# Two graph layers: softmax-weighted neighbour sums, then edge-aware multi-head attention

A Trainium2 kernel in raw Bass, and a series of changes to it. Each change is traced through the code, then its result is given.

The kernel takes the edges in 416 groups of up to four 128-edge tiles, gathers the source rows with indirect DMAs, and sums them per destination by matmuls against one-hot matrices. Each group's sums are added into a 64-column window of a ring, `sums0` in the first layer and `sums1` in the second; the ring has 2048 columns and 64 more past its end, which `fold_ring` and `fold_ring1` add back to its start. Finished chunks of up to 512 nodes leave the ring for normalisation, for the query, key and value tables between the layers, and for the output after the second. A one-element `flag` computed from the inputs selects either this path or an ordered path that handles one edge at a time. Each engine runs its own instruction stream, and counted semaphores order the accesses between engines and between dependent instructions of one engine.

## The inputs

The reference program's inputs, by name, type and shape:

~~~text
x: float32 [12500, 96]
src: int32 [212500]
dst: int32 [212500]
edge_attr_96: float32 [212500, 96]
L0_gnn_W: float32 [96, 96]
L0_gnn_b: float32 [96]
L1_gnn_Wq: float32 [96, 96]
L1_gnn_bq: float32 [96]
L1_gnn_Wk: float32 [96, 96]
L1_gnn_bk: float32 [96]
L1_gnn_We: float32 [96, 96]
L1_gnn_be: float32 [96]
L1_gnn_Wv: float32 [96, 96]
L1_gnn_bv: float32 [96]
~~~

## The kernel

This version passes the check below. Parts that the changes do not touch are left out, as marked.

~~~python
from contextlib import ExitStack
import concourse.bass as bass
from concourse import mybir
from concourse.alu_op_type import AluOpType as ALU
FP32 = mybir.dt.float32
I32 = mybir.dt.int32
ACT = mybir.ActivationFunctionType
AX = mybir.AxisListType
DVE_ENGINE = mybir.EngineType.DVE
PE_ENGINE = mybir.EngineType.PE
POOL_ENGINE = mybir.EngineType.Pool
ACT_ENGINE = mybir.EngineType.Activation
SP_ENGINE = mybir.EngineType.SP
P = 128
NODES, EDGES, D, HEADS = 12500, 212500, 96, 8
HD = D // HEADS
NT = -(-NODES // P)
ET = -(-EDGES // P)
G = 4
NG = -(-ET // G)
TAIL_ROWS = -(-(EDGES - (ET - 1) * P) // 32) * 32
WIN = 64
CT = 4
CN = CT * P
NC = -(-NT // CT)
PER = -(-(CN * EDGES) // (NODES * G * P))
LAG = 4
RINGC = 4
RN = RINGC * CN
SW = RN + WIN
R0 = 8
R1 = 6
RO = 4
RE = 4
QA = 3
XP = 7
XN = NT * P // XP
W1 = D + HEADS
TINY = 1e-37
LIMIT = 64.0
EPS_MSG, EPS_LN, EPS_Z, CLIP = 1e-7, 1e-5, 1e-6, 5.0
def tiles_of_group(g):
    return min(G, ET - g * G)
def tiles_of_chunk(c):
    return min(CT, NT - c * CT)
def last_group(c):
    return min(PER * (c + 1) + LAG, NG - 1)
def build(nc, x, x_t, src_pt, dst_pt, first, ids, edge_t, w0, wqkv, we, out):
    ctx = ExitStack()
    with ctx:
        def sb(name, shape, dt=FP32):
            return ctx.enter_context(nc.sbuf_tensor(name, shape, dt))
        def ps(name, shape, dt=FP32):
            return ctx.enter_context(nc.psum_tensor(name, shape, dt))
        def sem(name):
            return ctx.enter_context(nc.semaphore(name))
        query = nc.dram_tensor("query", (NT * P + P, D), FP32, kind="Internal").ap()
        key_value = nc.dram_tensor("key_value", (NT * P, 2 * D), FP32, kind="Internal").ap()
        state0 = nc.dram_tensor("state0", (NT * P, 3 * D), FP32, kind="Internal").ap()
        state1 = nc.dram_tensor("state1", (NT * P, W1), FP32, kind="Internal").ap()
        projection = nc.dram_tensor("projection", (P, D), FP32, kind="Internal").ap()
# ... lines 62 to 137 left out
        s_wi = sem("s_wi")
        s_row = [sem(f"s_row{r}") for r in range(R0)]
        s_relu = sem("s_relu")
        s_exp = sem("s_exp")
# ... lines 142 to 208 left out
        s_proj = sem("s_proj")
        s_pcp = sem("s_pcp")
        s_pst = sem("s_pst")
        why = "first nodes of the groups are node numbers, and the ring's columns are below its length"
        def irregular(engine, kind):
            engine.wait_ge(s_flag, 1)
            return nc.values_load_multi_w_load_instructions(
                flag[0:1, 0:1], engines=[kind], min_val=0, max_val=1,
                skip_runtime_bounds_check_because="it is 0 or 1")[1][0]
        def group_values(kind, table, g, top):
            n = min(4, NG - g)
            return nc.values_load_multi_w_load_instructions(
                table[0:1, g:g + n], engines=[kind], min_val=0, max_val=top,
                skip_runtime_bounds_check_because=why)[1]
        def ring(c):
            return (c % RINGC) * CN
        block = ctx.enter_context(nc.Block())
        @block.sync
        def _(sp):
            def store_tables(c):
                b, n = c % 2, tiles_of_chunk(c)
                sp.wait_ge(s_ev, c * CT + n)
                lo, hi = c * CN, c * CN + n * P
                sp.dma_start(query[lo:hi, :].rearrange("(k p) c -> p k c", p=P),
                             qkv[:, b, 0:n, 0:D]).then_inc(s_kvw[b], 16)
                sp.dma_start(key_value[lo:hi, :].rearrange("(k p) c -> p k c", p=P),
                             qkv[:, b, 0:n, D:3 * D]).then_inc(s_kvw[b], 16)
            def store_out(c):
                b, n = c % 2, tiles_of_chunk(c)
                sp.wait_ge(s_y2, c + 1)
                sp.dma_start(out[:, c * CT:c * CT + n, :], outs[:, b, 0:n, :]).then_inc(s_out[b], 16)
            def tables_written():
                for b in range(2):
                    sp.wait_ge(s_kvw[b], 32 * ((NC + 1 - b) // 2))
            sp.dma_start(src_i[:, 0:R0 * G], src_pt[:, 0:R0 * G]).then_inc(s_src[0], 16)
            sp.dma_start(dst_i[:, :], dst_pt).then_inc(s_dst, 16)
            sp.dma_start(base[:, :], first.to_broadcast([P, NG])).then_inc(s_dst, 16)
            sp.dma_start(src_i[:, R0 * G:NG * G], src_pt[:, R0 * G:NG * G]).then_inc(s_src[1], 16)
            for b in range(XP):
                sp.dma_start(xt[:, b * XN:(b + 1) * XN], x_t[:, b * XN:(b + 1) * XN]).then_inc(s_x[b], 16)
# ... lines 249 to 253 left out
            def edge_by_edge(gathers, s_edge, s_loaded, s_done, s_stored, state, new_state, before_tile=None):
                with sp.Fori(0, NG) as g:
                    for k in range(G):
                        t = g * G + k
                        sp.dma_start(e_ids, ids[bass.ds(t, 1), :]).then_inc(s_edge, 16)
                        sp.wait_ge(s_edge, g * (16 * G) + 16 * (k + 1))
                        sp.nop(nofuse=True)
                        if before_tile:
                            before_tile(g, k)
                        with sp.Fori(0, P) as u:
                            src, dst = (nc.values_load_multi_w_load_instructions(
                                e_ids[0:1, bass.ds(u + lo, 1)], engines=[SP_ENGINE], min_val=0, max_val=NT * P - 1,
                                skip_runtime_bounds_check_because="ids are node numbers")[1][0] for lo in (0, P))
                            rows_of = {"src": src, "dst": dst, "edge": u}
                            for to, table, which in gathers:
                                sp.dma_start(to, table[bass.ds(rows_of[which], 1), :]).then_inc(s_loaded, 16)
                            sp.wait_ge(s_done, g * (G * P) + u + (k * P + 1))
                            sp.nop(nofuse=True)
                            sp.dma_start(state[bass.ds(dst, 1), :], new_state).then_inc(s_stored, 16)
                            sp.wait_ge(s_stored, g * (16 * G * P) + u * 16 + (k * 16 * P + 16))
                            sp.nop(nofuse=True)
            with sp.If(1 - irregular(sp, SP_ENGINE)):
                def load_edges(g):
                    r, n = g % RE, tiles_of_group(g)
                    if g >= RE:
                        sp.wait_ge(s_ee, g - RE + 1)
                    sp.dma_start(ea[0:D, r, 0:n, :], edge_t[g].rearrange("c (k e) -> c k e", e=P)[:, 0:n, :]
                                 ).then_inc(s_ea[r], 16)
                def load_queries(g, node):
                    r = g % RE
                    if g >= RE:
                        sp.wait_ge(s_qe, g - RE + 1)
                    for half in range(2):
                        sp.dma_start(qw[half * WIN:(half + 1) * WIN, r, half * D:(half + 1) * D],
                                     query[bass.ds(node, WIN), :]).then_inc(s_qw[r], 16)
                for g in range(RE):
                    load_edges(g)
# ... lines 291 to 309 left out
            with sp.If(irregular(sp, SP_ENGINE)):
                flat0 = state0.rearrange("(k p) c -> p k c", p=P)
                flat1 = state1.rearrange("(k p) c -> p k c", p=P)
                sp.dma_start(flat0, zeros[:, :].unsqueeze(1).to_broadcast([P, NT, 3 * D])).then_inc(s_prep, 16)
                sp.dma_start(flat1, zeros[:, 0:W1].unsqueeze(1).to_broadcast([P, NT, W1])).then_inc(s_prep, 16)
                sp.wait_ge(s_prep, 32)
                edge_by_edge([(e_row[:, 0:D], x, "src"), (e_state, state0, "dst")], s_eids, s_load, s_new,
                             s_store, state0, e_state)
                for c in range(NC):
                    lo, n = c * CN, tiles_of_chunk(c) * P
                    if c >= RINGC:
                        sp.wait_ge(s_zero, c - RINGC + 2)
                    for j in range(2):
                        with nc.allow_non_contiguous_dma(reason="the ordered path turns its rows over"):
                            sp.dma_start(sums0[:, j, ring(c):ring(c) + n],
                                         state0[lo:lo + n, (j + 1) * D:(j + 2) * D].rearrange("n c -> c n")
                                         ).then_inc(s_back0, 16)
                    store_tables(c)
                tables_written()
                def project(g, k):
                    sp.dma_start(ea[0:D, 0, 0, :], edge_t[bass.ds(g, 1)].rearrange("a c n -> (a c) n")
                                 [:, k * P:(k + 1) * P]).then_inc(s_tin1, 16)
                    sp.wait_ge(s_pcp, g * G + (k + 1))
                    sp.nop(nofuse=True)
                    sp.dma_start(projection, prod[:, 0, 0, :]).then_inc(s_pst, 16)
                    sp.wait_ge(s_pst, g * (16 * G) + 16 * (k + 1))
                    sp.nop(nofuse=True)
                edge_by_edge([(e_row, key_value, "src"), (e_query, query, "dst"), (e_state[:, 0:W1], state1, "dst"),
                              (e_proj, projection, "edge")], s_eids1, s_load1, s_new1, s_store1, state1,
                             e_state[:, 0:W1], project)
                for c in range(NC):
                    lo, n = c * CN, tiles_of_chunk(c) * P
                    if c >= RINGC:
                        sp.wait_ge(s_zero1, c - RINGC + 2)
                    with nc.allow_non_contiguous_dma(reason="the ordered path turns its rows over"):
                        sp.dma_start(sums1[:, ring(c):ring(c) + n],
                                     state1[lo:lo + n, :].rearrange("n c -> c n")).then_inc(s_back1, 16)
                    store_out(c)
                sp.nop(nofuse=True)
            for b in range(2):
                sp.wait_ge(s_out[b], 16 * ((NC + 1 - b) // 2))
        @block.gpsimd
        def _(pool):
            pool.iota(iota_i[:, :], pattern=[[1, WIN]], base=0, channel_multiplier=0).then_inc(s_const, 1)
            pool.memset(ident[:, :], 1.0).then_inc(s_const, 1)
            pool.wait_ge(s_const, 2)
# ... lines 356 to 359 left out
            def gather(g, r, to, table, s):
                for u in range(tiles_of_group(g)):
                    n = TAIL_ROWS if g * G + u == ET - 1 else P
                    pool.indirect_dma_start(
                        out=to[0:n, r, u, :], out_offset=None, in_=table,
                        in_offset=bass.IndirectOffsetOnAxis(ap=src_i[0:n, g * G + u:g * G + u + 1], axis=0)
                    ).then_inc(s, 16)
            pool.wait_ge(s_src[0], 16)
            for g in range(R0):
                gather(g, g, xr, x, s_row[g])
            pool.wait_ge(s_src[1], 16)
            with pool.If(1 - irregular(pool, POOL_ENGINE)):
                for g in range(R0, NG):
                    pool.wait_ge(s_relu, g - R0 + 1)
                    gather(g, g % R0, xr, x, s_row[g % R0])
                for b in range(2):
                    pool.wait_ge(s_kvw[b], 32 * ((NC + 1 - b) // 2))
                for g in range(NG):
                    if g >= R1:
                        pool.wait_ge(s_vals, g - R1 + 1)
                    gather(g, g % R1, rows, key_value, s_row1[g % R1])
                pool.nop(nofuse=True)
        @block.tensor
        def _(pe):
# ... lines 384 to 396 left out
            def nodes_out(c):
                pe.wait_ge(s_msg, c + 1)
                if c:
                    pe.wait_ge(s_norm, c)
                for u in range(tiles_of_chunk(c)):
                    k = c * CT + u
                    nc.tensor.matmul(ps_y[:, u, :], mt[:, u * P:(u + 1) * P], w0_sb[:, :], start=True, stop=False)
                    last = nc.tensor.matmul(ps_y[:, u, :], xt[:, k * P:(k + 1) * P], wi_sb[:, :],
                                            start=False, stop=True)
                last.then_inc(s_y, 1)
            def turn_nodes(c):
                pe.wait_ge(s_norm, c + 1)
                if c:
                    pe.wait_ge(s_x1t, c)
                for u in range(tiles_of_chunk(c)):
                    last = nc.tensor.transpose(ps_xt[:, u * P:(u + 1) * P], x1[:, c * CT + u, :], ident[:, :])
                last.then_inc(s_xtr, 1)
            def project_nodes(c):
                pe.wait_ge(s_x1t, c + 1)
                for u in range(tiles_of_chunk(c)):
                    k = c * CT + u
                    if k >= 2:
                        pe.wait_ge(s_ev, k - 1)
                    nc.tensor.matmul(ps_qkv[k % 2], x1t[:, u * P:(u + 1) * P], wqkv_sb[:, :],
                                     start=True, stop=True).then_inc(s_qkv, 1)
            def turn_sums(c, n_added):
                pe.wait_ge(s_add1, n_added)
                if c and c % RINGC == 0:
                    pe.wait_ge(s_fold1, c // RINGC)
                if c:
                    pe.wait_ge(s_quot, c)
                for u in range(tiles_of_chunk(c)):
                    lo = ring(c) + u * P
                    last = nc.tensor.transpose(ps_z[:, u, :], sums1[:, lo:lo + P], ident[0:W1, 0:W1])
                last.then_inc(s_z, 1)
            with pe.If(1 - irregular(pe, PE_ENGINE)):
# ... lines 433 to 446 left out
                def node_stages(at):
                    for c in range(NC):
                        if last_group(c) + 1 == at:
                            nodes_out(c)
                        if last_group(c) + 5 == at:
                            turn_nodes(c)
                        if last_group(c) + 6 == at:
                            project_nodes(c)
# ... lines 455 to 463 left out
                def edge_products(g):
                    b, r = g % 2, g % RE
                    pe.wait_ge(s_ea[r], 16 * (g // RE + 1))
                    if g >= 2:
                        pe.wait_ge(s_pe, g - 1)
                    for u in range(tiles_of_group(g)):
                        last = nc.tensor.matmul(ps_e[b][:, u * D:(u + 1) * D], ea[:, r, u, :], we_sb[:, :],
                                                start=True, stop=True)
                    last.then_inc(s_ee, 1)
                def query_rows(g):
                    b, r = g % 2, g % RE
                    pe.wait_ge(s_oht, g + 1)
                    pe.wait_ge(s_qw[r], 32 * (g // RE + 1))
                    if g >= 2:
                        pe.wait_ge(s_pk, g - 1)
                    for j in range(2):
                        last = nc.tensor.matmul(ps_q[b][:, 2 * j * D:2 * (j + 1) * D], onehot_t[:, b, j, :],
                                                qw[:, r, :], start=True, stop=True)
                    last.then_inc(s_qe, 1)
                def turn_onehot(g):
                    pe.wait_ge(s_oh1, g + 1)
                    if g:
                        pe.wait_ge(s_oht, g)
                    for j in range(2):
                        last = nc.tensor.transpose(
                            ps_t[:, j * P:(j + 1) * P],
                            onehot[:, g % RO, 2 * j:2 * j + 2, :].rearrange("p a b -> p (a b)"), ident[:, :])
                    last.then_inc(s_tr1, 1)
                def sum_values(g):
                    b, n = g % 2, tiles_of_group(g)
                    pe.wait_ge(s_vals, g + 1)
                    if g >= 2:
                        pe.wait_ge(s_add1, g - 1)
                    for u in range(n):
                        last = nc.tensor.matmul(ps_sum1[b], vals[:, b, u, :], onehot[:, g % RO, u, :],
                                                start=u == 0, stop=u == n - 1)
                    last.then_inc(s_sum1, 1)
                turn_onehot(0)
                edge_products(0)
                query_rows(0)
                turn_onehot(1)
                for g in range(NG + 1):
                    if g + 1 < NG:
                        edge_products(g + 1)
                        query_rows(g + 1)
                    if g + 2 < NG:
                        turn_onehot(g + 2)
                    if g:
                        sum_values(g - 1)
                    for c in range(NC):
                        if last_group(c) + 3 == g:
                            turn_sums(c, last_group(c) + 1)
                for c in range(NC):
                    if last_group(c) + 3 > NG:
                        turn_sums(c, last_group(c) + 1)
                pe.nop(nofuse=True)
            with pe.If(irregular(pe, PE_ENGINE)):
                for c in range(NC):
                    nodes_out(c)
                    turn_nodes(c)
                    project_nodes(c)
                with pe.Fori(0, NG * G) as t:
                    pe.wait_ge(s_tin1, t * 16 + 16)
                    nc.tensor.matmul(ps_e[0][:, 0:D], ea[:, 0, 0, :], we_sb[:, :], start=True,
                                     stop=True).then_inc(s_proj, 1)
                for c in range(NC):
                    pe.wait_ge(s_back1, 16 * (c + 1))
                    turn_sums(c, 0)
                pe.nop(nofuse=True)
        @block.scalar
        def _(act):
            def root(c):
                n = tiles_of_chunk(c)
                act.wait_ge(s_var, c + 1)
                if c:
                    act.wait_ge(s_norm, c)
                nc.scalar.activation(std[:, 0:n], inv[:, 0:n], ACT.Sqrt).then_inc(s_std, 1)
            def copy_turned(c):
                n = tiles_of_chunk(c) * P
                act.wait_ge(s_xtr, c + 1)
                if c:
                    act.wait_ge(s_qkv, c * CT)
                nc.scalar.copy(x1t[0:D, 0:n], ps_xt[:, 0:n]).then_inc(s_x1t, 1)
            def copy_projected(c):
                if c >= 2:
                    act.wait_ge(s_kvw[c % 2], 32 * (c // 2))
                for u in range(tiles_of_chunk(c)):
                    k = c * CT + u
                    act.wait_ge(s_qkv, k + 1)
                    nc.scalar.copy(qkv[:, c % 2, u, :], ps_qkv[k % 2]).then_inc(s_ev, 1)
            def root1(c):
                n = tiles_of_chunk(c)
                act.wait_ge(s_var1, c + 1)
                nc.scalar.activation(std[:, 0:n], inv[:, 0:n], ACT.Sqrt).then_inc(s_std1, 1)
            with act.If(1 - irregular(act, ACT_ENGINE)):
                def relu_rows(g):
                    b, r, n = g % 2, g % R0, tiles_of_group(g)
                    act.wait_ge(s_row[r], 16 * G * (g // R0) + 16 * n)
                    if g >= 2:
                        act.wait_ge(s_p, g - 1)
                    nc.scalar.activation(relu[:, b, 0:n, :], xr[:, r, 0:n, :], ACT.Relu).then_inc(s_relu, 1)
                def exp_rows(g):
                    b, n = g % 2, tiles_of_group(g)
                    act.wait_ge(s_relu, g + 1)
                    if g >= 2:
                        act.wait_ge(s_sum, g - 1)
                    nc.scalar.activation(ex[:, b, 0:n, 0:D], relu[:, b, 0:n, :], ACT.Exp,
                                         bias=gneg[:, :]).then_inc(s_exp, 1)
                def node_stages(at):
                    for c in range(NC):
                        if last_group(c) + 2 == at:
                            root(c)
                        if last_group(c) + 5 == at:
                            copy_turned(c)
                        if last_group(c) + 6 == at:
                            copy_projected(c)
                act.wait_ge(s_gneg, 1)
                relu_rows(0)
                for g in range(NG):
# ... lines 583 to 588 left out
                def copy_onehot(g):
                    act.wait_ge(s_tr1, g + 1)
                    if g >= 2:
                        act.wait_ge(s_qe, g - 1)
                    nc.scalar.copy(onehot_t[:, g % 2, :, :].rearrange("p a b -> p (a b)"), ps_t).then_inc(s_oht, 1)
                def exp_scores(g):
                    b, n = g % 2, tiles_of_group(g)
                    act.wait_ge(s_clip, g + 1)
                    if g >= 2:
                        act.wait_ge(s_sum1, g - 1)
                    nc.scalar.activation(vals[:, b, 0:n, D:W1], score[:, b, 0:n, :], ACT.Exp).then_inc(s_exp1, 1)
                copy_onehot(0)
                copy_onehot(1)
                for g in range(NG):
                    if g + 2 < NG:
                        copy_onehot(g + 2)
                    exp_scores(g)
                    for c in range(NC):
                        if last_group(c) + 6 == g:
                            root1(c)
                for c in range(NC):
                    if last_group(c) + 6 >= NG:
                        root1(c)
                act.nop(nofuse=True)
            with act.If(irregular(act, ACT_ENGINE)):
                with act.Fori(0, NG * G * P) as n:
                    act.wait_ge(s_diff, n + 1)
                    nc.scalar.activation(e_diff, e_diff, ACT.Exp).then_inc(s_eexp, 1)
                for c in range(NC):
                    root(c)
                    copy_turned(c)
                    copy_projected(c)
                with act.Fori(0, NG * G) as t:
                    act.wait_ge(s_proj, t + 1)
                    nc.scalar.copy(prod[:, 0, 0, :], ps_e[0][:, 0:D]).then_inc(s_pcp, 1)
                    with act.Fori(0, P) as u:
                        act.wait_ge(s_clip1, t * P + u + 1)
                        nc.scalar.activation(e_prod[:, 0:HEADS], e_prod[:, 0:HEADS], ACT.Exp).then_inc(s_eexp1, 1)
                for c in range(NC):
                    root1(c)
                act.nop(nofuse=True)
        @block.vector
        def _(dve):
            chain = [0]
            def link(ins):
                chain[0] += 1
                ins.then_inc(s_dve, 1)
                dve.wait_ge(s_dve, chain[0])
            V = nc.vector
            V.memset(zeros[:, :], 0.0)
            V.memset(ones[:, :], 1.0)
            V.memset(ea[D:D + 1, :, :, :], 1.0)
            V.memset(mt[D:D + 1, :], 1.0)
            V.memset(x1t[D:D + 1, :], 1.0)
            V.memset(qw[:, :, :], 0.0)
            V.memset(both[:, :], 0.0)
            V.memset(onehot[:, :, :, :], 0.0).then_inc(s_init, 1)
            V.memset(sums0[:, :, :], 0.0).then_inc(s_zero, 1)
            V.memset(sums1[:, :], 0.0).then_inc(s_zero1, 1)
            dve.wait_ge(s_const, 4)
            V.tensor_copy(iota_w[:, :], iota_i[:, :])
            dve.wait_ge(s_dst, 32)
            first_node = base[:, :].unsqueeze(2).to_broadcast([P, NG, G])
            V.tensor_scalar(slot[:, :], base[0:1, :], RN - 1, None, ALU.bitwise_and)
            shift = PER - 1 - LAG
            V.tensor_tensor(ahead[:, :], base[:, :], done_to[:, shift:shift + NG], ALU.subtract)
            link(V.tensor_tensor(rel[:, :, :], dst_i[:, :].rearrange("p (g k) -> p g k", k=G), first_node,
                                 ALU.subtract))
            V.tensor_reduce(lim[:, 0:1], rel[:, :, :], AX.XY, ALU.max)
            V.tensor_reduce(lim[:, 1:2], rel[:, :, :], AX.XY, ALU.min)
            V.tensor_reduce(lim[:, 2:3], ahead[:, :], AX.X, ALU.max)
            link(V.tensor_reduce(lim[:, 3:4], ahead[:, :], AX.X, ALU.min))
            V.tensor_scalar(lim[:, 0:1], lim[:, 0:1], float(WIN - 1), None, ALU.is_gt)
            V.tensor_scalar(lim[:, 1:2], lim[:, 1:2], 0.0, None, ALU.is_lt)
            V.tensor_scalar(lim[:, 2:3], lim[:, 2:3], float(RN - WIN), None, ALU.is_gt)
            link(V.tensor_scalar(lim[:, 3:4], lim[:, 3:4], 0.0, None, ALU.is_lt))
            dve.wait_ge(s_init, 1)
            V.tensor_reduce(both[:, 1:2], lim[:, :], AX.X, ALU.max).then_inc(s_both, 1)
            def make_onehot(g, s):
                n = tiles_of_group(g)
                V.tensor_tensor(onehot[:, g % RO, 0:n, :], iota_w[:, :].unsqueeze(1).to_broadcast([P, n, WIN]),
                                rel[:, g, 0:n].unsqueeze(2).to_broadcast([P, n, WIN]), ALU.is_equal).then_inc(s, 1)
            for b in range(XP):
                dve.wait_ge(s_x[b], 16)
                last = V.tensor_reduce(xmax[0:D, b:b + 1], xt[:, b * XN:(b + 1) * XN], AX.X, ALU.max)
            link(last)
            V.tensor_reduce(both[0:D, 0:1], xmax[0:D, :], AX.X, ALU.max).then_inc(s_both, 1)
            dve.wait_ge(s_w, 48)
            V.tensor_scalar(wqkv_sb[:, 0:D], wqkv_sb[:, 0:D], float(HD) ** -0.5, None, ALU.mult).then_inc(s_wi, 1)
            V.tensor_tensor(wi_sb[:, :], w0_sb[0:D, :], ident[0:D, 0:D], ALU.add).then_inc(s_wi, 1)
            dve.wait_ge(s_flat, 1)
            link(V.tensor_reduce(top1[:, 0:2], ps_misc[0:1, 0:2 * P].rearrange("p (a b) -> p a b", b=P), AX.X, ALU.max))
            V.tensor_scalar(top1[:, 2:3], top1[:, 0:1], 0.0, -1.0, ALU.max, ALU.mult).then_inc(s_top, 1)
            link(V.tensor_scalar(top1[:, 3:4], top1[:, 0:1], LIMIT, None, ALU.is_gt))
            V.tensor_tensor(flag[:, :], top1[:, 3:4], top1[:, 1:2], ALU.max).then_inc(s_flag, 1)
            dve.wait_ge(s_spread, 1)
            V.tensor_copy(gneg[:, :], ps_misc[:, 2 * P:2 * P + 1]).then_inc(s_gneg, 1)
            def messages(c):
                o, n = ring(c), tiles_of_chunk(c) * P
                if c:
                    dve.wait_ge(s_y, c)
                V.tensor_scalar(mt[0:D, 0:n], sums0[:, 0, o:o + n], TINY, None, ALU.max).then_inc(s_ma, 1)
                dve.wait_ge(s_ma, 2 * c + 1)
                V.reciprocal(mt[0:D, 0:n], mt[0:D, 0:n]).then_inc(s_ma, 1)
                dve.wait_ge(s_ma, 2 * c + 2)
                V.tensor_tensor(mt[0:D, 0:n], mt[0:D, 0:n], sums0[:, 1, o:o + n], ALU.mult).then_inc(s_msg, 1)
                dve.wait_ge(s_msg, c + 1)
                V.memset(sums0[:, :, o:o + n], 0.0).then_inc(s_zero, 1)
            def node_stats(c):
                n = tiles_of_chunk(c)
# ... lines 699 to 706 left out
                dve.wait_ge(s_ag, c + 1)
                V.tensor_scalar(inv[:, 0:n], mv[:, 0:n, 1], EPS_LN, None, ALU.add).then_inc(s_ve, 1)
                dve.wait_ge(s_ve, c + 1)
                V.reciprocal(inv[:, 0:n], inv[:, 0:n]).then_inc(s_var, 1)
            def node_norm(c):
                dve.wait_ge(s_std, c + 1)
                for u in range(tiles_of_chunk(c)):
                    last = V.tensor_scalar(x1[:, c * CT + u, :], ps_y[:, u, :], mv[:, u, 0:1], std[:, u:u + 1],
                                           ALU.subtract, ALU.mult)
                last.then_inc(s_norm, 1)
            def quotients(c):
                n = tiles_of_chunk(c)
                o = ring(c)
                dve.wait_ge(s_z, c + 1)
                V.memset(sums1[:, o:o + n * P], 0.0).then_inc(s_zero1, 1)
                V.tensor_scalar(zr[:, 0:n, :], ps_z[:, 0:n, D:W1], EPS_Z, None, ALU.add).then_inc(s_zr, 1)
                dve.wait_ge(s_zr, 2 * c + 1)
                V.reciprocal(zr[:, 0:n, :], zr[:, 0:n, :]).then_inc(s_zr, 1)
# ... lines 725 to 728 left out
                dve.wait_ge(s_quot, c + 1)
                V.tensor_tensor(ys[:, 0:n, :], ys[:, 0:n, :], x1[:, c * CT:c * CT + n, :], ALU.add).then_inc(s_res, 1)
            def out_stats(c):
                n = tiles_of_chunk(c)
# ... lines 733 to 740 left out
                dve.wait_ge(s_ag1, c + 1)
                V.tensor_scalar(inv[:, 0:n], mv[:, 0:n, 1], EPS_LN, None, ALU.add).then_inc(s_ve1, 1)
                dve.wait_ge(s_ve1, c + 1)
                V.reciprocal(inv[:, 0:n], inv[:, 0:n]).then_inc(s_var1, 1)
            def out_norm(c):
                dve.wait_ge(s_std1, c + 1)
                if c >= 2:
                    dve.wait_ge(s_out[c % 2], 16 * (c // 2))
                for u in range(tiles_of_chunk(c)):
                    last = V.tensor_scalar(outs[:, c % 2, u, :], ys[:, u, :], mv[:, u, 0:1], std[:, u:u + 1],
                                           ALU.subtract, ALU.mult)
                last.then_inc(s_y2, 1)
            with dve.If(1 - irregular(dve, DVE_ENGINE)):
                def weigh_rows(g):
                    b, n = g % 2, tiles_of_group(g)
                    dve.wait_ge(s_exp, g + 1)
                    V.scalar_tensor_tensor(out=ex[:, b, 0:n, D:2 * D], in0=relu[:, b, 0:n, :], scalar=EPS_MSG,
                                           in1=ex[:, b, 0:n, 0:D], op0=ALU.add, op1=ALU.mult).then_inc(s_p, 1)
                def add_rows(g, at):
                    dve.wait_ge(s_sum, g + 1)
                    if g:
                        dve.wait_ge(s_add, g)
                    else:
                        dve.wait_ge(s_zero, 1)
                    acc = sums0[:, :, bass.ds(at, WIN)]
                    V.tensor_tensor(acc, acc, ps_sum0[g % 2], ALU.add).then_inc(s_add, 1)
                def fold_ring(c):
                    dve.wait_ge(s_add, last_group(c) + 1)
                    link(V.tensor_tensor(sums0[:, :, 0:WIN], sums0[:, :, 0:WIN], sums0[:, :, RN:SW], ALU.add))
                    link(V.memset(sums0[:, :, RN:SW], 0.0))
                def node_stages(at):
                    for c in range(NC):
                        if last_group(c) == at:
                            if c and c % RINGC == 0:
                                fold_ring(c)
                            dve.wait_ge(s_add, at + 1)
                            messages(c)
                        if last_group(c) + 2 == at:
                            node_stats(c)
                        if last_group(c) + 4 == at:
                            node_norm(c)
                make_onehot(0, s_oh)
                make_onehot(1, s_oh)
                for g in range(NG + 1):
                    if g < NG:
                        weigh_rows(g)
                    if g + 2 < NG:
                        if g >= 2:
                            dve.wait_ge(s_sum, g - 1)
                        make_onehot(g + 2, s_oh)
                    if g:
                        if (g - 1) % 4 == 0:
                            cols = group_values(DVE_ENGINE, slot, g - 1, RN - 1)
                        add_rows(g - 1, cols[(g - 1) % 4])
                        node_stages(g - 1)
                for at in range(NG, NG + 5):
                    node_stages(at)
                def key_products(g):
                    b, r, n = g % 2, g % R1, tiles_of_group(g)
                    dve.wait_ge(s_row1[r], 16 * G * (g // R1) + 16 * n)
                    dve.wait_ge(s_qe, g + 1)
                    V.tensor_tensor(prod[:, b, 0:n, :], rows[:, r, 0:n, 0:D],
                                    ps_q[b][:, 0:n * D].rearrange("p (a b) -> p a b", b=D), ALU.mult).then_inc(s_pk, 1)
                def weigh_values(g):
                    b, r, n = g % 2, g % R1, tiles_of_group(g)
                    dve.wait_ge(s_exp1, g + 1)
                    V.tensor_tensor(vals[:, b, 0:n, 0:D].rearrange("p a (h d) -> p a h d", d=HD),
                                    rows[:, r, 0:n, D:2 * D].rearrange("p a (h d) -> p a h d", d=HD),
                                    vals[:, b, 0:n, D:W1].unsqueeze(3).to_broadcast([P, n, HEADS, HD]),
                                    ALU.mult).then_inc(s_vals, 1)
                def edge_scores(g):
                    b, n = g % 2, tiles_of_group(g)
                    dve.wait_ge(s_pk, g + 1)
                    V.tensor_tensor(prod[:, b, 0:n, :], prod[:, b, 0:n, :],
                                    ps_e[b][:, 0:n * D].rearrange("p (a b) -> p a b", b=D), ALU.mult).then_inc(s_pe, 1)
                def add_values(g, at):
                    dve.wait_ge(s_sum1, g + 1)
                    if g:
                        dve.wait_ge(s_add1, g)
                    else:
                        dve.wait_ge(s_zero1, 1)
                    acc = sums1[:, bass.ds(at, WIN)]
                    V.tensor_tensor(acc, acc, ps_sum1[g % 2], ALU.add).then_inc(s_add1, 1)
                def head_sums(g):
                    b, n = g % 2, tiles_of_group(g)
                    dve.wait_ge(s_pe, g + 1)
                    V.tensor_reduce(score[:, b, 0:n, :], prod[:, b, 0:n, :].rearrange("p a (h d) -> p a h d", d=HD),
                                    AX.X, ALU.add).then_inc(s_red, 1)
                def clip_scores(g):
                    b, n = g % 2, tiles_of_group(g)
                    dve.wait_ge(s_red, g + 1)
                    V.tensor_scalar(score[:, b, 0:n, :], score[:, b, 0:n, :], -CLIP, CLIP, ALU.max,
                                    ALU.min).then_inc(s_clip, 1)
                def fold_ring1(c):
                    dve.wait_ge(s_add1, last_group(c) + 1)
                    link(V.tensor_tensor(sums1[:, 0:WIN], sums1[:, 0:WIN], sums1[:, RN:SW], ALU.add))
                    V.memset(sums1[:, RN:SW], 0.0).then_inc(s_fold1, 1)
                def out_stages(at):
                    for c in range(NC):
                        if last_group(c) == at and c and c % RINGC == 0:
                            fold_ring1(c)
                        if last_group(c) + 2 == at:
                            quotients(c)
                        if last_group(c) + 3 == at:
                            out_stats(c)
                        if last_group(c) + 5 == at:
                            out_norm(c)
                dve.wait_ge(s_sum, NG)
                make_onehot(0, s_oh1)
                make_onehot(1, s_oh1)
                for g in range(NG + 2):
                    if g < NG:
                        key_products(g)
                    if 0 < g <= NG:
                        weigh_values(g - 1)
                    if g < NG:
                        edge_scores(g)
                    if g >= 2:
                        if (g - 2) % 4 == 0:
                            cols = group_values(DVE_ENGINE, slot, g - 2, RN - 1)
                        add_values(g - 2, cols[(g - 2) % 4])
                    if g < NG:
# ... lines 863 to 872 left out
            with dve.If(irregular(dve, DVE_ENGINE)):
                top, weight, weighted = (e_state[:, k * D:(k + 1) * D] for k in range(3))
                m = e_row[:, 0:D]
                with dve.Fori(0, NG * G * P) as n:
                    dve.wait_ge(s_load, n * 32 + 32)
                    V.tensor_scalar(m, m, 0.0, EPS_MSG, ALU.max, ALU.add).then_inc(s_one, 1)
                    dve.wait_ge(s_one, n * 5 + 1)
                    V.tensor_tensor(e_prod, top, m, ALU.max).then_inc(s_one, 1)
# ... lines 881 to 889 left out
                    dve.wait_ge(s_one, n * 5 + 4)
                    V.tensor_tensor(weight, weight, e_diff[:, D:2 * D], ALU.add).then_inc(s_one, 1)
                    V.tensor_tensor(weighted, weighted, m, ALU.add).then_inc(s_new, 1)
                    dve.wait_ge(s_one, n * 5 + 5)
                for c in range(NC):
# ... lines 895 to 900 left out
                with dve.Fori(0, NG * G * P) as n:
# ... lines 902 to 905 left out
                    dve.wait_ge(s_one1, n * 5 + 2)
                    V.tensor_reduce(e_score, e_query.rearrange("p (h d) -> p h d", d=HD), AX.X, ALU.add).then_inc(s_one1, 1)
                    dve.wait_ge(s_one1, n * 5 + 3)
                    V.tensor_scalar(e_score, e_score, -CLIP, CLIP, ALU.max, ALU.min).then_inc(s_clip1, 1)
                    dve.wait_ge(s_eexp1, n + 1)
                    V.tensor_tensor(e_row[:, D:2 * D].rearrange("p (h d) -> p h d", d=HD),
                                    e_row[:, D:2 * D].rearrange("p (h d) -> p h d", d=HD),
                                    e_score.unsqueeze(2).to_broadcast([1, HEADS, HD]), ALU.mult).then_inc(s_one1, 1)
                    V.tensor_tensor(total, total, e_score, ALU.add).then_inc(s_one1, 1)
                    dve.wait_ge(s_one1, n * 5 + 5)
                    V.tensor_tensor(e_state[:, 0:D], e_state[:, 0:D], e_row[:, D:2 * D], ALU.add).then_inc(s_new1, 1)
                for c in range(NC):
                    if c and c % RINGC == 0:
# ... lines 919 to 923 left out
def kernel(x, src, dst, edge_attr_96, L0_gnn_W, L0_gnn_b, L1_gnn_Wq, L1_gnn_bq, L1_gnn_Wk, L1_gnn_bk,
# ... lines 925 to 950 left out
    aps = [nc.dram_tensor(k, v.shape, mybir.dt.from_np(v.dtype), kind="ExternalInput").ap()
           for k, v in arrays.items()]
    out = nc.dram_tensor("out", (P, NT, D), FP32, kind="ExternalOutput").ap()
# ... lines 954 to 957 left out
~~~

## The check

Each version is built for the chip and then run in the instruction-level simulator with its race detector on. The run must end, and the outputs must be finite and agree with the reference within bounds. A version can fail by a data race (a PSUM bank conflict among them), a semaphore race, a deadlock, NaN or inf, wrong values, a read of memory that it has not written, or a refusal by the build. The simulator fills memory that was never written with NaN and refuses most reads of bytes that still belong to an earlier tile.

## Change 1, to the kernel above

This one passes the check and is taken as given; some later changes start from it.

~~~diff
--- before.py
+++ after.py
@@ -331,7 +331,7 @@
                                  [:, k * P:(k + 1) * P]).then_inc(s_tin1, 16)
                     sp.wait_ge(s_pcp, g * G + (k + 1))
                     sp.nop(nofuse=True)
-                    sp.dma_start(projection, prod[:, 0, 0, :]).then_inc(s_pst, 16)
+                    sp.dma_start(projection, rows[:, 0, 0, 0:D]).then_inc(s_pst, 16)
                     sp.wait_ge(s_pst, g * (16 * G) + 16 * (k + 1))
                     sp.nop(nofuse=True)
                 edge_by_edge([(e_row, key_value, "src"), (e_query, query, "dst"), (e_state[:, 0:W1], state1, "dst"),
@@ -620,7 +620,7 @@
                     copy_projected(c)
                 with act.Fori(0, NG * G) as t:
                     act.wait_ge(s_proj, t + 1)
-                    nc.scalar.copy(prod[:, 0, 0, :], ps_e[0][:, 0:D]).then_inc(s_pcp, 1)
+                    nc.scalar.copy(rows[:, 0, 0, 0:D], ps_e[0][:, 0:D]).then_inc(s_pcp, 1)
                     with act.Fori(0, P) as u:
                         act.wait_ge(s_clip1, t * P + u + 1)
                         nc.scalar.activation(e_prod[:, 0:HEADS], e_prod[:, 0:HEADS], ACT.Exp).then_inc(s_eexp1, 1)
~~~

## Change 2, on top of change 1

~~~diff
--- before.py
+++ after.py
@@ -620,7 +620,7 @@
                     copy_projected(c)
                 with act.Fori(0, NG * G) as t:
                     act.wait_ge(s_proj, t + 1)
-                    nc.scalar.copy(rows[:, 0, 0, 0:D], ps_e[0][:, 0:D]).then_inc(s_pcp, 1)
+                    nc.scalar.copy(prod[:, 0, 0, :], ps_e[0][:, 0:D]).then_inc(s_pcp, 1)
                     with act.Fori(0, P) as u:
                         act.wait_ge(s_clip1, t * P + u + 1)
                         nc.scalar.activation(e_prod[:, 0:HEADS], e_prod[:, 0:HEADS], ACT.Exp).then_inc(s_eexp1, 1)
@@ -766,7 +766,7 @@
                     V.tensor_tensor(acc, acc, ps_sum0[g % 2], ALU.add).then_inc(s_add, 1)
                 def fold_ring(c):
                     dve.wait_ge(s_add, last_group(c) + 1)
-                    link(V.tensor_tensor(sums0[:, :, 0:WIN], sums0[:, :, 0:WIN], sums0[:, :, RN:SW], ALU.add))
+                    V.tensor_tensor(sums0[:, :, 0:WIN], sums0[:, :, 0:WIN], sums0[:, :, RN:SW], ALU.add)
                     link(V.memset(sums0[:, :, RN:SW], 0.0))
                 def node_stages(at):
                     for c in range(NC):
@@ -833,7 +833,7 @@
                                     ALU.min).then_inc(s_clip, 1)
                 def fold_ring1(c):
                     dve.wait_ge(s_add1, last_group(c) + 1)
-                    link(V.tensor_tensor(sums1[:, 0:WIN], sums1[:, 0:WIN], sums1[:, RN:SW], ALU.add))
+                    V.tensor_tensor(sums1[:, 0:WIN], sums1[:, 0:WIN], sums1[:, RN:SW], ALU.add)
                     V.memset(sums1[:, RN:SW], 0.0).then_inc(s_fold1, 1)
                 def out_stages(at):
                     for c in range(NC):
~~~

The change points the ordered path's scalar copy at `prod[:, 0, 0, :]` and takes `link` off the adds in `fold_ring` and `fold_ring1`. Two things are to be checked: whether the bytes of `rows` that `project` stores to `projection` are those the copy before `s_pcp` wrote, and whether each fold's add is ordered before the memset of columns `RN:SW` and the later readers of columns `0:WIN`.

The DMA in `project` follows `sp.wait_ge(s_pcp, g * G + (k + 1))` and reads `rows[:, 0, 0, 0:D]`, as in the version it starts from. The copy that raises `s_pcp` now writes `prod[:, 0, 0, :]`. The count matches, but the store sends bytes that this copy did not write. This fault lies in the ordered path, which needs `flag` at 1.

The folds stand in the opposite branch. `last_group(4)` is 17 * 5 + 4 = 89, so `fold_ring(4)` waits for 90 on `s_add`, which counts the window adds only. Its own add reads `sums0[:, :, RN:SW]`, columns 2048 to 2111, and the memset behind it writes them. The add increments nothing, and the remaining `link` waits after the memset.

By the Trainium skill's page "VectorE: DVE Perf Modes", a Vector instruction that is not held starts before the earlier one has drained. The memset has no input and starts on the add's partition, so nothing holds it. Its write races with the add's read, before `messages(4)` reads `0:WIN`. `fold_ring1` has the same gap a layer later, behind `dve.wait_ge(s_sum, NG)`.

Verdict: it fails with a data race.

Result: the version failed with a data race.

~~~text
RaceCondition: Single-core race (core 0)
WRITE(sums0) without proper synchronization with prior op READ(sums0) which is DVE instruction #385, but this WRITE is only synchronized with DVE instructions through #384.
Prior Instruction I-39127 : DVE TensorTensor wait:S[s_add]>=90 out=[dt.float32@sums0_set:[[4224, 96], [2112, 2], [1, 64]]] in=[dt.float32@sums0_set:[[4224, 96], [2112, 2], [1, 64]], dt.float32@sums0_set+2048:[[4224, 96], [2112, 2], [1, 64]]] op=AluOpType.add 
Current Instruction I-39128 : DVE Memset out=[dt.float32@sums0_set+2048:[[4224, 96], [2112, 2], [1, 64]]] mode=Const constant=0  update:S[s_dve]++1
~~~

## Change 3, on top of change 1

~~~diff
--- before.py
+++ after.py
@@ -833,7 +833,7 @@
                                     ALU.min).then_inc(s_clip, 1)
                 def fold_ring1(c):
                     dve.wait_ge(s_add1, last_group(c) + 1)
-                    link(V.tensor_tensor(sums1[:, 0:WIN], sums1[:, 0:WIN], sums1[:, RN:SW], ALU.add))
+                    V.tensor_tensor(sums1[:, 0:WIN], sums1[:, 0:WIN], sums1[:, RN:SW], ALU.add)
                     V.memset(sums1[:, RN:SW], 0.0).then_inc(s_fold1, 1)
                 def out_stages(at):
                     for c in range(NC):
~~~

The change takes `link` off the add in `fold_ring1`, so that the add neither increments `s_dve` nor is waited for before the memset. Two things are to be checked: whether the add has read `sums1[:, RN:SW]` before the memset clears it, and whether the memset's increment of `s_fold1` also tells `turn_sums` that the add's write to `sums1[:, 0:WIN]` has landed.

The first fold of this layer is `fold_ring1(4)`: `last_group(4)` is 17 * 5 + 4 = 89, and `dve.wait_ge(s_add1, last_group(c) + 1)` asks for 90, a count raised only by the adds of `add_values`. The fold's add then reads columns 0 to 63 and columns 2048 to 2111 of `sums1`. The next DVE instruction is `V.memset(sums1[:, RN:SW], 0.0)`, which writes columns 2048 to 2111. `link` supplied both the increment of `s_dve` and the wait for it; both are gone, so later links still match `chain`, but no semaphore stands between the two instructions.

Queue order alone does not close that gap: the Trainium skill's page "VectorE: DVE Perf Modes" says that the drain after an op is not a data-visibility fence. The memset's write is unordered against the add's read.

`turn_sums(4)` waits for `s_fold1` at 4 // 4 = 1, and in this branch the memset raises it. The add's write to `0:WIN` precedes that count. The race on `RN:SW` is met earlier, when the memset issues.

Verdict: it fails with a data race.

Result: the version failed with a data race.

~~~text
RaceCondition: Single-core race (core 0)
WRITE(sums1) without proper synchronization with prior op READ(sums1) which is DVE instruction #2462, but this WRITE is only synchronized with DVE instructions through #2459.
Prior Instruction I-46102 : DVE TensorTensor wait:S[s_add1]>=90 out=[dt.float32@sums1_set:[[2112, 104], [1, 64]]] in=[dt.float32@sums1_set:[[2112, 104], [1, 64]], dt.float32@sums1_set+2048:[[2112, 104], [1, 64]]] op=AluOpType.add 
Current Instruction I-46103 : DVE Memset out=[dt.float32@sums1_set+2048:[[2112, 104], [1, 64]]] mode=Const constant=0  update:S[s_fold1]++1
~~~

## Change 4, to the kernel above

~~~diff
--- before.py
+++ after.py
@@ -506,8 +506,6 @@
                     if g + 1 < NG:
                         edge_products(g + 1)
                         query_rows(g + 1)
-                    if g + 2 < NG:
-                        turn_onehot(g + 2)
                     if g:
                         sum_values(g - 1)
                     for c in range(NC):
@@ -558,7 +556,7 @@
             with act.If(1 - irregular(act, ACT_ENGINE)):
                 def relu_rows(g):
                     b, r, n = g % 2, g % R0, tiles_of_group(g)
-                    act.wait_ge(s_row[r], 16 * G * (g // R0) + 16 * n)
+                    act.wait_ge(s_row[r], 16 * (g // R0) + 16)
                     if g >= 2:
                         act.wait_ge(s_p, g - 1)
                     nc.scalar.activation(relu[:, b, 0:n, :], xr[:, r, 0:n, :], ACT.Relu).then_inc(s_relu, 1)
~~~

The change removes the `turn_onehot(g + 2)` call from the tensor engine's second group loop and lowers the count of `s_row[r]` that `relu_rows` waits for. Two things are to be checked: whether `s_tr1` reaches every count that `copy_onehot` waits for, and whether the wait in `relu_rows` covers all of the group's gathers into `xr[:, r, 0:n, :]`.

`s_tr1` is raised once by each `turn_onehot`, and the calls left are `turn_onehot(0)` and `turn_onehot(1)`, so it stops at 2. In the scalar engine's second loop `copy_onehot(2)` waits for 3. It would never raise `s_oht` to 3, for which `query_rows(2)` on the tensor engine waits, so the second layer would stall. That loop comes after the whole first layer.

`relu_rows(0)` comes first, directly after `act.wait_ge(s_gneg, 1)`. Group 0 has four tiles, so `gather` issues four indirect DMAs on `s_row[0]`, each adding 16, for 64 in all. The activation reads `xr[:, 0, 0:4, :]`, which all four write, but its wait is now 16 * 0 + 16 = 16.

The Trainium skill's page "DMA: Bandwidth & Descriptors" explains that the 16 of a DMA issued from GpSimd is made of single increments from 16 engines, and that DMAs in flight on one semaphore mix their counts. A value of 16 can come from the first gather or from parts of several, with up to 48 increments outstanding. Different completions can satisfy the wait, and it does not cover the rows that are read.

Verdict: it fails with a semaphore race.

Result: the version failed with a semaphore race.

~~~text
SemaphoreRace: Activation (I-30224) waits for semaphore $121 s_row0 >= 16, which can be met by Pool (I-5753) (incremented it to 16) and also by Pool (I-5762) (incremented it to 64): on hardware the wait may pass after either.
~~~
